# Graph-attention layer in raw engine code: LayerNorm and projection prologue, byte-packed adjacency, split high/low fp16 sums over fp8 masks, and a general fallback branch

A Trainium2 kernel in raw Bass, reviewed for correctness before it was run.

## The reference

~~~python
import numpy as np
import jax
import jax.numpy as jnp
def _softmax(x, axis=-1):
    return jax.nn.softmax(x, axis=axis)
def _gelu(x):
    return jax.nn.gelu(x, approximate=True)
def _silu(x):
    return jax.nn.silu(x)
def _sigmoid(x):
    return jax.nn.sigmoid(x)
def _layernorm(x, axis=-1, eps=1e-05):
    m = jnp.mean(x, axis=axis, keepdims=True)
    v = jnp.var(x, axis=axis, keepdims=True)
    return (x - m) / jnp.sqrt(v + eps)
def _scatter_add(tgt, idx, src, axis=0):
    return tgt.at[idx].add(src)
def _segment_sum(src, seg, n):
    return jax.ops.segment_sum(src, seg, n)
kernel_name = 'mk_adj_preln_d1_adj_r2_d7ee50'
def setup_inputs(seed: int=0):
    np.random.seed(seed)
    _w = jnp.asarray
    def _rec_inputs():
        import jax
        import jax.numpy as jnp
        _gk = jax.random.key(seed)
        x = -0.000929 + 1 * jax.random.normal(jax.random.fold_in(_gk, 1), (4096, 128), jnp.float32)
        _a = jax.random.bernoulli(jax.random.fold_in(_gk, 2), 0.000976562, (4096, 4096))
        _a = jnp.logical_or(_a, jnp.swapaxes(_a, -1, -2))
        _a = jnp.logical_or(_a, jnp.eye(4096, dtype=bool))
        adj = _a.astype(jnp.int32)
        return (x, adj)
    x, adj = _rec_inputs()
    def _L0_gnn_setup():
        import jax, jax.numpy as jnp
        import numpy as np
        N = 4096
        IN_F = 128
        OUT_F = 128
        ALPHA = 0.2
        NEG_INF = -9000000000000000.0
        key = jax.random.key(seed)
        k1, k2, k3, k4, k5 = jax.random.split(key, 5)
        mole_out = jax.random.normal(k1, (N, IN_F), dtype=jnp.float32)
        adj = jax.random.randint(k2, (N, N), 0, 2, dtype=jnp.int32)
        W = jax.random.normal(k3, (IN_F, OUT_F), dtype=jnp.float32) / np.sqrt(IN_F)
        a1 = jax.random.normal(k4, (OUT_F,), dtype=jnp.float32) / np.sqrt(2 * OUT_F)
        a2 = jax.random.normal(k5, (OUT_F,), dtype=jnp.float32) / np.sqrt(2 * OUT_F)
        return {'mole_out': mole_out, 'adj': adj, 'W': W, 'a1': a1, 'a2': a2}
    _L0_gnn_all = _L0_gnn_setup()
    _L0_gnn_in = {k: v for k, v in _L0_gnn_all.items() if k in ('W', 'a1', 'a2')}
    del _L0_gnn_all
    return {'x': x, 'adj': adj, 'L0_gnn_W': _L0_gnn_in['W'], 'L0_gnn_a1': _L0_gnn_in['a1'], 'L0_gnn_a2': _L0_gnn_in['a2']}
def reference(x, adj, L0_gnn_W, L0_gnn_a1, L0_gnn_a2):
    import jax
    import jax.numpy as jnp
    def _L0_gnn_ref(mole_out, adj, W, a1, a2):
        import jax, jax.numpy as jnp
        import numpy as np
        N = 4096
        IN_F = 128
        OUT_F = 128
        ALPHA = 0.2
        NEG_INF = -9000000000000000.0
        Wh = mole_out @ W
        s1 = Wh @ a1
        s2 = Wh @ a2
        e = jax.nn.leaky_relu(s1[:, None] + s2[None, :], negative_slope=ALPHA)
        att = jnp.where(adj > 0, e, NEG_INF)
        att = jax.nn.softmax(att, axis=1)
        h_prime = att @ Wh
        return jax.nn.elu(h_prime)
    h = jnp.maximum(_layernorm(x, axis=-1), 0.0)
    x = x + _L0_gnn_ref(h, adj, L0_gnn_W, L0_gnn_a1, L0_gnn_a2)
    return x
_drawn_inputs = setup_inputs
def setup_inputs(seed=0):
    import zlib
    import numpy as np
    out = dict(_drawn_inputs(seed))
    spreads = {}
    factors = {}
    for name, (base, spread) in spreads.items():
        noise = np.random.default_rng([zlib.crc32(name.encode()), seed]).standard_normal(out[name].shape)
        drawn = base * np.exp(spread * noise) if base else spread * noise
        out[name] = jnp.asarray(drawn.astype(out[name].dtype))
    for name, factor in factors.items():
        out[name] = (out[name] * factor).astype(out[name].dtype)
    return out
~~~

## The kernel

A first version; none has passed the check yet.

The kernel computes `x + elu(softmax(mask(leaky_relu(s1+s2))) @ Wh)` without building the 4096×4096 score matrix. Because `exp(leaky_relu(u))` factorises on each side of zero, every row needs only two masked sums. Edges are packed as bytes, transposed four at a time as fp32 words, split by the sign of `s1+s2`, and used as fp8 stationary operands against high and low fp16 halves of `Wh*F`. A device-computed `flag` selects this path when the spread of `s2` and the column norms of `W` permit; otherwise an ordinary masked softmax runs.

~~~python
import concourse.bass as bass
from concourse import mybir
from contextlib import ExitStack
def build(nc, x, adj, W, a1, a2, out):
    f32, i32 = mybir.dt.float32, mybir.dt.int32
    f16, u8, i8, fp8 = mybir.dt.float16, mybir.dt.uint8, mybir.dt.int8, mybir.dt.float8e4
    ALU = mybir.AluOpType
    ACT = mybir.ActivationFunctionType
    AX = mybir.AxisListType
    N, D = x.shape
    P = 128
    B = 4
    G = N // (P * B)
    S = G * B
    GC = P * B
    H = 2
    HC = N // H
    HG = G // H
    HS = S // H
    GH = B * H
    C = D + 1
    TILES = B
    ALPHA = 0.2
    NEG_INF = -9000000000000000.0
    EPS = 1e-5
    SPREAD = 8.0
    EDGE = 8
    DEN_SCALE = 2.0 ** 14
    WH_SCALE = 2.0 ** 11
    SSQ_MIN, SSQ_MAX = 1e-30, 1e30
    x_v = x.rearrange("(w p b) d -> p w (b d)", p=P, b=B)
    out_v = out.rearrange("(w p b) d -> w p (b d)", p=P, b=B)
    adj_v = adj.rearrange("(w p b) j -> w b p j", p=P, b=B)
    ctx = ExitStack()
    with ctx:
        def sb(name, shape, dt):
            return ctx.enter_context(nc.sbuf_tensor(name, shape, dt))
        def sem(name):
            return ctx.enter_context(nc.semaphore(name))
        x_sb = sb("x_sb", [P, S, D], f32)
        T_mem = sb("T_mem", [P, 2 * N], f32)
        hT = T_mem[:, 0:N].rearrange("p (s q) -> p s q", q=P)
        T8 = T_mem[:, :].bitcast(i8).rearrange("p (r w i b) -> p r w i b", r=2, w=G, b=B)
        T32 = T_mem[:, :].bitcast(i32).rearrange("p (r w i) -> p r w i", r=2, w=G)
        s1row = sb("s1row", [P, N], f32)
        WhM = sb("WhM", [P, S * C], f32)
        Wh = WhM[:, :].rearrange("p (s c) -> p s c", c=C)
        part = WhM[:, 0:2064].rearrange("p (s a c) -> p s a c", s=B, a=2)
        both = WhM[:, 2064:3096].rearrange("p (s c) -> p s c", s=B)
        num = WhM[:, 3096:3612].rearrange("p (s c) -> p s c", s=B)
        hp = WhM[:, 3612:4124].rearrange("p (s d) -> p s d", s=B)
        YA = sb("YA", [P, S, 2 * C], f16)
        YB = sb("YB", [P, S, 2 * C], f16)
        adj_sb = sb("adj_sb", [P, TILES, N], i32)
        V = sb("V", [P, H, HC], u8)
        AT = sb("AT", [P, H, HG, P], i32)
        BT = sb("BT", [P, H, HG, P], i32)
        scratch = sb("scratch", [P, 4 * B * C], f32)
        h_sb = scratch[:, 0:2 * GC].rearrange("p (r s d) -> p r s d", r=2, s=B)
        prodA = scratch[:, 0:2 * B * C].rearrange("p (r s c) -> p r s c", r=2, s=B)
        prodB = scratch[:, 2 * B * C:4 * B * C].rearrange("p (r s c) -> p r s c", r=2, s=B)
        eneg = scratch[:, 0:GC].rearrange("p (s d) -> p s d", s=B)
        res = scratch[:, GC:2 * GC].rearrange("p (s d) -> p s d", s=B)
        ident = sb("ident", [P, P], f32)
        ones = sb("ones", [P, P], f32)
        Wext = sb("Wext", [P, D + 2], f32)
        W_sb = sb("W_sb", [P, D], f32)
        wtmp = sb("wtmp", [P, D], f32)
        a_sb = sb("a_sb", [P, 2, D], f32)
        warep = sb("warep", [P, 2, P], f32)
        norm = sb("norm", [P, D], f32)
        unscale = sb("unscale", [P, D], f32)
        half = sb("half", [P, D], f32)
        minushalf = sb("minushalf", [P, S], f32)
        minusone = sb("minusone", [P, B], f32)
        stats = sb("stats", [P, S, 6], f32)
        mv = sb("mv", [P, S, 2], f32)
        veps = sb("veps", [P, S], f32)
        rstd = sb("rstd", [P, S], f32)
        nmr = sb("nmr", [P, S], f32)
        hsum = sb("hsum", [P, G], f32)
        hsum1 = sb("hsum1", [P, 1], f32)
        hsumrep = sb("hsumrep", [P, P], f32)
        meanS = sb("meanS", [P, C], f32)
        s12 = sb("s12", [P, S, 2], f32)
        mm = sb("mm", [P, 2], f32)
        mmT = sb("mmT", [2, 1], f32)
        mmD = sb("mmD", [2, 2], f32)
        mmB = sb("mmB", [P, 2], f32)
        sF = sb("sF", [P, S], f32)
        u08 = sb("u08", [P, 2, S], f32)
        F1 = sb("F1", [P, S], f32)
        F2 = sb("F2", [P, S], f32)
        E = sb("E", [P, 2, S], f32)
        ssq_lim = sb("ssq_lim", [P, 2], f32)
        ok = sb("ok", [P, 4], f32)
        flag = sb("flag", [P, 1], i32)
        nonei = sb("nonei", [P, B], f32)
        zm = sb("zm", [P, C], f32)
        rec = sb("rec", [P, B], f32)
        g_adj = adj_sb[:, 0, :]
        g_e = adj_sb[:, 1, :].bitcast(f32)
        g_m = adj_sb[:, 2, :].bitcast(f32)
        g_s2row = adj_sb[:, 3, :].bitcast(f32)
        g_PT = YA[:, :, :].rearrange("p s c -> p (s c)")[:, 0:4 * GC].bitcast(f32).rearrange(
            "p (r c) -> p r c", r=2)
        g_hp = scratch[:, 2 * GC:3 * GC].rearrange("p (s d) -> p s d", s=B)
        g_nmax = sb("g_nmax", [P, 1], f32)
        g_den = sb("g_den", [P, 1], f32)
        g_rec = sb("g_rec", [P, 1], f32)
        def bank(name):
            return ctx.enter_context(nc.psum_tensor(name, [P, 512], f32))
        TP = [bank("TP0"), bank("TP1")]
        PA = [bank("PA0"), bank("PA1")]
        PB = [bank("PB0"), bank("PB1")]
        PS12 = bank("PS12")
        PMISC = bank("PMISC")
        NX = 4
        x_loaded = [sem(f"x_loaded{i}") for i in range(NX)]
        w_loaded = sem("w_loaded")
        a_loaded = sem("a_loaded")
        adj_loaded = [sem(f"adj_loaded{i}") for i in range(TILES)]
        consts_set = sem("consts_set")
        ident_ready = sem("ident_ready")
        wsq_ready = sem("wsq_ready")
        ssq_done = sem("ssq_done")
        ssq_read = sem("ssq_read")
        norm_ready = sem("norm_ready")
        scale_step = sem("scale_step")
        wa_step = sem("wa_step")
        wext_ready = sem("wext_ready")
        stats_done = sem("stats_done")
        mv_done = sem("mv_done")
        veps_ready = sem("veps_ready")
        rstd_ready = sem("rstd_ready")
        nmr_ready = sem("nmr_ready")
        h_ready = sem("h_ready")
        h_transposed = sem("h_transposed")
        hT_ready = sem("hT_ready")
        wh_done = sem("wh_done")
        wh_stored = sem("wh_stored")
        row_done = sem("row_done")
        row_stored = sem("row_stored")
        hsum_step = sem("hsum_step")
        mean_done = sem("mean_done")
        mean_ready = sem("mean_ready")
        s12_ready = sem("s12_ready")
        mm_step = sem("mm_step")
        mm_transposed = sem("mm_transposed")
        mm_spread = sem("mm_spread")
        mmB_ready = sem("mmB_ready")
        exps_in = sem("exps_in")
        exps_ready = sem("exps_ready")
        ok_step = sem("ok_step")
        flag_ready = sem("flag_ready")
        prodA_ready = sem("prodA_ready")
        prodB_ready = sem("prodB_ready")
        highA_ready = sem("highA_ready")
        highB_ready = sem("highB_ready")
        ya_ready = sem("ya_ready")
        yb_ready = sem("yb_ready")
        signs_ready = sem("signs_ready")
        v_ready = sem("v_ready")
        v_transposed = sem("v_transposed")
        bt_ready = sem("bt_ready")
        at_ready = sem("at_ready")
        half_summed = sem("half_summed")
        part_ready = sem("part_ready")
        end_step = sem("end_step")
        both_ready = sem("both_ready")
        neg_ready = sem("neg_ready")
        eneg_ready = sem("eneg_ready")
        res_ready = sem("res_ready")
        out_stored = sem("out_stored")
        g_row_done = sem("g_row_done")
        g_row_stored = sem("g_row_stored")
        g_loaded = sem("g_loaded")
        g_step = sem("g_step")
        g_p_ready = sem("g_p_ready")
        g_transposed = sem("g_transposed")
        g_pt_ready = sem("g_pt_ready")
        g_summed = sem("g_summed")
        g_end_step = sem("g_end_step")
        g_neg_ready = sem("g_neg_ready")
        g_eneg_ready = sem("g_eneg_ready")
        g_res_ready = sem("g_res_ready")
        g_stored = sem("g_stored")
        def slots(w):
            return slice(w * B, (w + 1) * B)
        def per_slot(a, n):
            return a.unsqueeze(2).to_broadcast([P, B, n])
        def fp8_slot(words, b):
            return words.bitcast(fp8).rearrange("p (i b) -> p i b", b=B)[:, :, b]
        block = ctx.enter_context(nc.Block())
        @block.sync
        def _(sp):
            for i in range(NX):
                n = G // NX
                sp.dma_start(x_sb[:, i * S // NX:(i + 1) * S // NX, :].rearrange("p (w b) d -> p w (b d)", b=B),
                             x_v[:, i * n:(i + 1) * n, :]).then_inc(x_loaded[i], 16)
            for t in range(TILES):
                sp.dma_start(adj_sb[:, t, :], adj_v[0, t]).then_inc(adj_loaded[t], 16)
            sp.wait_ge(flag_ready, 1)
            usual = sp.value_load(flag[0:1, 0:1], min_val=0, max_val=1)
            with sp.If(usual > 0):
                with sp.Fori(1, G) as w:
                    for b in range(B):
                        sp.wait_ge(v_ready, w * GH - GH + H * (b + 1))
                        sp.dma_start(adj_sb[:, b, :], adj_v[w, b]).then_inc(adj_loaded[b], 16)
                    sp.wait_ge(res_ready, w)
                    sp.dma_start(out_v[w - 1], res.rearrange("p s d -> p (s d)")).then_inc(out_stored, 16)
                sp.wait_ge(res_ready, G)
                sp.dma_start(out_v[G - 1], res.rearrange("p s d -> p (s d)")).then_inc(out_stored, 16)
                sp.wait_ge(out_stored, 16 * G)
            with sp.Else():
                for t in range(TILES):
                    sp.wait_ge(adj_loaded[t], 16)
                with sp.Fori(0, G) as w:
                    for b in range(B):
                        sp.wait_ge(g_step, w * (B * 5) + b * 5)
                        sp.dma_start(g_adj, adj_v[w, b]).then_inc(g_loaded, 16)
                    sp.wait_ge(g_res_ready, w * B + B)
                    sp.dma_start(out_v[w], res.rearrange("p s d -> p (s d)")).then_inc(g_stored, 16)
                sp.wait_ge(g_stored, 16 * G)
        @block.gpsimd
        def _(pool):
            pool.memset(ones[:, :], 1.0).then_inc(consts_set, 1)
            pool.memset(half[:, :], 0.5).then_inc(consts_set, 1)
            pool.memset(minushalf[:, :], -0.5).then_inc(consts_set, 1)
            pool.memset(minusone[:, :], -1.0).then_inc(consts_set, 1)
            pool.memset(Wh[:, :, D:C], DEN_SCALE).then_inc(consts_set, 1)
            pool.memset(meanS[:, D:C], DEN_SCALE).then_inc(consts_set, 1)
            pool.memset(ident[:, :], 0.0).then_inc(consts_set, 1)
            pool.wait_ge(consts_set, 7)
            pool.affine_select(out=ident[:, :], in_=ident[:, :], compare_op=ALU.not_equal, fill=1.0,
                               base=0, pattern=[[-1, P]], channel_multiplier=1).then_inc(ident_ready, 1)
            pool.wait_ge(ssq_read, 1)
            pool.tensor_tensor(norm[:, :], norm[:, :], half[:, :], ALU.pow).then_inc(norm_ready, 1)
            n = S // NX
            for i in range(NX):
                q = slice(i * n, (i + 1) * n)
                pool.wait_ge(veps_ready, i + 1)
                pool.tensor_tensor(rstd[:, q], veps[:, q], minushalf[:, q], ALU.pow).then_inc(rstd_ready, 1)
            pool.wait_ge(flag_ready, 1)
            usual = pool.value_load(flag[0:1, 0:1], min_val=0, max_val=1)
            with pool.If(usual > 0):
                pool.wait_ge(exps_ready, 3)
                pool.wait_ge(wh_stored, G)
                pool.wait_ge(h_transposed, G)
                for w in range(G):
                    if w >= 2:
                        pool.wait_ge(yb_ready, w - 1)
                    pool.tensor_tensor(prodB[:, w % 2], Wh[:, slots(w), :], per_slot(F2[:, slots(w)], C),
                                       ALU.mult).then_inc(prodB_ready, 1)
                    pool.wait_ge(highB_ready, w + 1)
                    pool.wait_ge(prodB_ready, w + 1)
                    pool.tensor_tensor(YB[:, slots(w), C:2 * C], prodB[:, w % 2], YB[:, slots(w), 0:C],
                                       ALU.subtract).then_inc(yb_ready, 1)
                pool.wait_ge(mean_ready, 1)
                END = 9
                with pool.Fori(0, G) as w:
                    e = w * END
                    pool.wait_ge(part_ready, w * (2 * B) + 2 * B)
                    pool.wait_ge(res_ready, w)
                    pool.tensor_tensor(both, part[:, :, 0, :], part[:, :, 1, :], ALU.add).then_inc(both_ready, 1)
                    pool.wait_ge(both_ready, w + 1)
                    pool.tensor_tensor(num, both[:, :, 0:C], both[:, :, C:2 * C], ALU.add).then_inc(end_step, 1)
                    pool.wait_ge(end_step, e + 1)
                    pool.tensor_scalar(nonei[:, :], num[:, :, D], 0.0, None, ALU.is_equal).then_inc(end_step, 1)
                    pool.wait_ge(end_step, e + 2)
                    pool.tensor_tensor(both[:, :, 0:C], meanS[:, :].unsqueeze(1).to_broadcast([P, B, C]),
                                       per_slot(nonei[:, :], C), ALU.mult).then_inc(end_step, 1)
                    pool.wait_ge(end_step, e + 3)
                    pool.tensor_tensor(num, num, both[:, :, 0:C], ALU.add).then_inc(end_step, 1)
                    pool.wait_ge(end_step, e + 4)
                    pool.tensor_tensor(rec[:, :], num[:, :, D], minusone[:, :], ALU.pow).then_inc(end_step, 1)
                    pool.wait_ge(end_step, e + 5)
                    pool.tensor_tensor(hp, num[:, :, 0:D], per_slot(rec[:, :], D), ALU.mult).then_inc(end_step, 1)
                    pool.wait_ge(end_step, e + 6)
                    pool.tensor_tensor(hp, hp, unscale[:, :].unsqueeze(1).to_broadcast([P, B, D]),
                                       ALU.mult).then_inc(end_step, 1)
                    pool.wait_ge(end_step, e + 7)
                    pool.tensor_scalar(eneg, hp, 0.0, None, ALU.min).then_inc(neg_ready, 1)
                    pool.wait_ge(neg_ready, w + 1)
                    pool.tensor_scalar(hp, hp, 0.0, -1.0, ALU.max, ALU.add).then_inc(end_step, 1)
                    pool.wait_ge(end_step, e + 8)
                    pool.tensor_tensor(hp, hp, x_sb[:, bass.ds(w * B, B), :], ALU.add).then_inc(end_step, 1)
                    pool.wait_ge(end_step, e + 9)
                    pool.wait_ge(eneg_ready, w + 1)
                    pool.wait_ge(out_stored, w * 16)
                    pool.tensor_tensor(res, hp, eneg, ALU.add).then_inc(res_ready, 1)
        @block.vector
        def _(dve):
            dve.wait_ge(w_loaded, 16)
            dve.tensor_tensor(wtmp[:, :], W_sb[:, :], W_sb[:, :], ALU.mult).then_inc(wsq_ready, 1)
            dve.wait_ge(a_loaded, 32)
            dve.wait_ge(consts_set, 7)
            for a in range(2):
                if a:
                    dve.wait_ge(wa_step, 2)
                dve.tensor_tensor(hsumrep[:, :], W_sb[:, :], a_sb[:, a, :], ALU.mult).then_inc(wa_step, 1)
                dve.wait_ge(wa_step, 2 * a + 1)
                dve.tensor_reduce(Wext[:, D + a:D + a + 1], hsumrep[:, :], AX.X, ALU.add).then_inc(wa_step, 1)
            dve.wait_ge(wa_step, 4)
            for a in range(2):
                dve.tensor_scalar(warep[:, a, :], ones[:, :], Wext[:, D + a:D + a + 1], None,
                                  ALU.mult).then_inc(wext_ready, 1)
            dve.wait_ge(ssq_done, 1)
            dve.tensor_scalar(norm[:, :], PMISC[:, 0:D], SSQ_MIN, None, ALU.max).then_inc(ssq_read, 1)
            dve.tensor_reduce(ssq_lim[:, 0:1], PMISC[:, 0:D], AX.X, ALU.min).then_inc(ok_step, 1)
            dve.tensor_reduce(ssq_lim[:, 1:2], PMISC[:, 0:D], AX.X, ALU.max).then_inc(ok_step, 1)
            def row_stats(i):
                n = S // NX
                dve.wait_ge(x_loaded[i], 16)
                for s in range(i * n, (i + 1) * n):
                    dve.bn_stats(stats[:, s, :], x_sb[:, s, :]).then_inc(stats_done, 1)
                for s in range(i * n, (i + 1) * n):
                    dve.wait_ge(stats_done, s + 1)
                    dve.bn_aggr(mv[:, s, :], stats[:, s, :]).then_inc(mv_done, 1)
                dve.wait_ge(mv_done, (i + 1) * n)
                dve.tensor_scalar(veps[:, i * n:(i + 1) * n], mv[:, i * n:(i + 1) * n, 1], EPS, None,
                                  ALU.add).then_inc(veps_ready, 1)
            def row_shift(i):
                q = slice(i * (S // NX), (i + 1) * (S // NX))
                dve.wait_ge(rstd_ready, i + 1)
                dve.scalar_tensor_tensor(nmr[:, q], mv[:, q, 0], -1.0, rstd[:, q], ALU.mult,
                                         ALU.mult).then_inc(nmr_ready, 1)
            row_stats(0)
            dve.wait_ge(norm_ready, 1)
            dve.tensor_scalar(unscale[:, :].bitcast(i32), norm[:, :].bitcast(i32), 0x7F800000, None,
                              ALU.bitwise_and).then_inc(scale_step, 1)
            dve.wait_ge(scale_step, 1)
            dve.reciprocal(wtmp[:, :], unscale[:, :]).then_inc(scale_step, 1)
            dve.wait_ge(scale_step, 2)
            dve.scalar_tensor_tensor(Wext[:, 0:D], wtmp[:, :], WH_SCALE, W_sb[:, :], ALU.mult,
                                     ALU.mult).then_inc(wext_ready, 1)
            dve.tensor_scalar(unscale[:, :], unscale[:, :], DEN_SCALE / WH_SCALE, None,
                              ALU.mult).then_inc(scale_step, 1)
            row_shift(0)
            for i in range(1, NX):
                row_stats(i)
                row_shift(i)
            for w in range(G):
                dve.wait_ge(wh_done, w + 1)
                dve.tensor_copy(Wh[:, slots(w), 0:D], PA[w % 2][:, 0:B * D].rearrange(
                    "p (s d) -> p s d", s=B)).then_inc(wh_stored, 1)
                dve.wait_ge(row_done, w + 1)
                dve.tensor_copy(s1row[:, w * GC:(w + 1) * GC], PB[w % 2][:, :]).then_inc(row_stored, 1)
            dve.tensor_copy(s12[:, :, :], PS12[:, 0:2 * S].rearrange("p (s a) -> p s a", a=2)).then_inc(s12_ready, 1)
            dve.wait_ge(s12_ready, 1)
            dve.tensor_reduce(mm[:, 0:1], s12[:, :, 1], AX.X, ALU.max).then_inc(mm_step, 1)
            dve.tensor_reduce(mm[:, 1:2], s12[:, :, 1], AX.X, ALU.min, negate=True).then_inc(mm_step, 1)
            dve.wait_ge(mm_transposed, 1)
            dve.tensor_reduce(mmT[:, :], PMISC[0:2, 0:P], AX.X, ALU.max).then_inc(mm_step, 1)
            dve.wait_ge(mm_step, 3)
            dve.tensor_scalar(mmD[:, :], ident[0:2, 0:2], mmT[:, :], None, ALU.mult).then_inc(mm_step, 1)
            dve.wait_ge(mm_spread, 1)
            dve.tensor_copy(mmB[:, :], PMISC[:, 0:2]).then_inc(mmB_ready, 1)
            dve.wait_ge(mmB_ready, 1)
            dve.tensor_scalar(sF[:, :], s12[:, :, 1], mmB[:, 0:1], None, ALU.subtract).then_inc(exps_in, 1)
            dve.tensor_scalar(u08[:, 0, :], s12[:, :, 0], mmB[:, 0:1], 1.0 - ALPHA, ALU.add,
                              ALU.mult).then_inc(exps_in, 1)
            dve.wait_ge(exps_in, 2)
            dve.tensor_scalar(u08[:, 1, :], u08[:, 0, :], -1.0, 0.0, ALU.mult, ALU.min).then_inc(exps_in, 1)
            dve.wait_ge(exps_in, 3)
            dve.tensor_scalar(u08[:, 0, :], u08[:, 0, :], 0.0, None, ALU.min).then_inc(exps_in, 1)
            dve.tensor_tensor(ok[:, 0:1], mmB[:, 0:1], mmB[:, 1:2], ALU.add).then_inc(ok_step, 1)
            dve.wait_ge(ok_step, 3)
            dve.tensor_scalar(ok[:, 1:2], ok[:, 0:1], SPREAD, None, ALU.is_le).then_inc(ok_step, 1)
            dve.wait_ge(ok_step, 4)
            dve.scalar_tensor_tensor(ok[:, 2:3], ssq_lim[:, 0:1], SSQ_MIN, ok[:, 1:2], ALU.is_ge,
                                     ALU.mult).then_inc(ok_step, 1)
            dve.wait_ge(ok_step, 5)
            dve.scalar_tensor_tensor(flag[:, :], ssq_lim[:, 1:2], SSQ_MAX, ok[:, 2:3], ALU.is_le,
                                     ALU.mult).then_inc(flag_ready, 1)
            dve.wait_ge(hT_ready, G)
            dve.tensor_reduce(hsum1[:, :], hsum[:, :], AX.X, ALU.add).then_inc(hsum_step, 1)
            dve.wait_ge(hsum_step, 1)
            dve.tensor_scalar(hsumrep[:, :], ones[:, :], hsum1[:, :], 1.0 / N, ALU.mult,
                              ALU.mult).then_inc(hsum_step, 1)
            dve.wait_ge(mean_done, 1)
            dve.tensor_copy(meanS[:, 0:D], PMISC[:, 0:D]).then_inc(mean_ready, 1)
            dve.wait_ge(flag_ready, 1)
            usual = dve.value_load(flag[0:1, 0:1], min_val=0, max_val=1)
            with dve.If(usual > 0):
                def code_edges(w, b, hf):
                    dve.wait_ge(adj_loaded[b], w * 16 + 16)
                    dve.tensor_scalar(V[:, hf, :], adj_sb[:, b, hf * HC:(hf + 1) * HC], 0.0, float(EDGE),
                                      ALU.is_gt, ALU.mult).then_inc(v_ready, 1)
                for hf in range(H):
                    code_edges(0, 0, hf)
                dve.wait_ge(exps_ready, 2)
                dve.wait_ge(h_transposed, G)
                for w in range(G):
                    if w >= 2:
                        dve.wait_ge(ya_ready, w - 1)
                    dve.tensor_tensor(prodA[:, w % 2], Wh[:, slots(w), :], per_slot(F1[:, slots(w)], C),
                                      ALU.mult).then_inc(prodA_ready, 1)
                    dve.wait_ge(highA_ready, w + 1)
                    dve.wait_ge(prodA_ready, w + 1)
                    dve.tensor_tensor(YA[:, slots(w), C:2 * C], prodA[:, w % 2], YA[:, slots(w), 0:C],
                                      ALU.subtract).then_inc(ya_ready, 1)
                def group(w, last):
                    for r in range(GH):
                        b, hf = r // H, r % H
                        k = w * GH + r
                        words = TP[hf][:, :].bitcast(i32).rearrange("p (v i) -> p v i", v=HG)
                        dve.wait_ge(v_transposed, k + 1)
                        dve.wait_ge(signs_ready, w * S + (hf + 1) * HS)
                        signs = T32[:, w % 2, hf * HG:(hf + 1) * HG, b * P:(b + 1) * P]
                        dve.tensor_tensor(BT[:, hf], words, signs, ALU.bitwise_and).then_inc(bt_ready, 1)
                        if not (last and r + H >= GH):
                            code_edges(w + (r + H) // GH, (b + 1) % B, hf)
                        dve.wait_ge(bt_ready, k + 1)
                        dve.tensor_tensor(AT[:, hf], words, BT[:, hf], ALU.bitwise_xor).then_inc(at_ready, 1)
                with dve.Fori(0, G - 1) as w:
                    group(w, False)
                group(G - 1, True)
            with dve.Else():
                dve.wait_ge(adj_loaded[3], 16)
                for w in range(G):
                    dve.wait_ge(g_row_done, w + 1)
                    dve.tensor_copy(g_s2row[:, w * GC:(w + 1) * GC].rearrange("m (p b) -> m b p", b=B),
                                    PB[w % 2][:, :].rearrange("m (b p) -> m b p", b=B)).then_inc(g_row_stored, 1)
                dve.wait_ge(g_row_stored, G)
                dve.wait_ge(adj_loaded[1], 16)
                dve.wait_ge(adj_loaded[2], 16)
                with dve.Fori(0, G) as w:
                    for b in range(B):
                        k = w * B + b
                        s = bass.ds(w * B + b, 1)
                        g = k * 5
                        dve.wait_ge(g_p_ready, k)
                        dve.tensor_scalar(g_e, g_s2row, s12[:, s, 0], None, ALU.add).then_inc(g_step, 1)
                        dve.wait_ge(g_step, g + 1)
                        dve.scalar_tensor_tensor(g_e, g_e, ALPHA, g_e, ALU.mult, ALU.max).then_inc(g_step, 1)
                        dve.wait_ge(g_loaded, k * 16 + 16)
                        dve.wait_ge(g_transposed, k * G)
                        dve.tensor_scalar(g_m, g_adj, 0.0, -1.0, ALU.is_gt, ALU.add).then_inc(g_step, 1)
                        dve.wait_ge(g_step, g + 3)
                        dve.scalar_tensor_tensor(g_e, g_m, -NEG_INF, g_e, ALU.mult, ALU.add).then_inc(g_step, 1)
                        dve.wait_ge(g_step, g + 4)
                        dve.tensor_reduce(g_nmax[:, :], g_e, AX.X, ALU.max, negate=True).then_inc(g_step, 1)
                        for i in range(G):
                            dve.wait_ge(g_transposed, k * G + i + 1)
                            if i >= 2:
                                dve.wait_ge(g_summed, k * G + i - 1)
                            dve.tensor_copy(g_PT[:, i % 2, :], TP[i % 2][:, :]).then_inc(g_pt_ready, 1)
                        h = k * 5
                        dve.wait_ge(g_summed, k * G + G)
                        dve.tensor_scalar(g_rec[:, :], g_den[:, :], DEN_SCALE, None, ALU.mult).then_inc(g_end_step, 1)
                        dve.wait_ge(g_end_step, h + 1)
                        dve.reciprocal(g_rec[:, :], g_rec[:, :]).then_inc(g_end_step, 1)
                        dve.wait_ge(g_end_step, h + 2)
                        dve.scalar_tensor_tensor(g_hp[:, b, :], PA[0][:, 0:D], g_rec[:, :], unscale[:, :], ALU.mult,
                                                 ALU.mult).then_inc(g_end_step, 1)
                        dve.wait_ge(g_end_step, h + 3)
                        dve.tensor_scalar(eneg[:, b, :], g_hp[:, b, :], 0.0, None, ALU.min).then_inc(g_neg_ready, 1)
                        dve.wait_ge(g_neg_ready, k + 1)
                        dve.tensor_scalar(g_hp[:, b, :], g_hp[:, b, :], 0.0, -1.0, ALU.max,
                                          ALU.add).then_inc(g_end_step, 1)
                        dve.wait_ge(g_end_step, h + 4)
                        dve.tensor_tensor(g_hp[:, b, :], g_hp[:, b, :], x_sb[:, s, :].rearrange("p s d -> p (s d)"),
                                          ALU.add).then_inc(g_end_step, 1)
                        dve.wait_ge(g_end_step, h + 5)
                        dve.wait_ge(g_eneg_ready, k + 1)
                        if b == 0:
                            dve.wait_ge(g_stored, w * 16)
                        dve.tensor_tensor(res[:, b, :], g_hp[:, b, :], eneg[:, b, :],
                                          ALU.add).then_inc(g_res_ready, 1)
        @block.scalar
        def _(act):
            act.dma_start(W_sb[:, :], W[:, :]).then_inc(w_loaded, 16)
            act.dma_start(a_sb[:, 0, :], a1.partition_broadcast(P)).then_inc(a_loaded, 16)
            act.dma_start(a_sb[:, 1, :], a2.partition_broadcast(P)).then_inc(a_loaded, 16)
            def store_hT(w):
                act.wait_ge(h_transposed, w + 1)
                act.activation(hT[:, slots(w), :], TP[w % 2][:, :].rearrange("p (s q) -> p s q", s=B), ACT.Copy,
                               accum_out=hsum[:, w:w + 1]).then_inc(hT_ready, 1)
            for w in range(G):
                act.wait_ge(nmr_ready, w * NX // G + 1)
                if w >= 2:
                    act.wait_ge(h_transposed, w - 1)
                for b in range(B):
                    s = w * B + b
                    act.activation(h_sb[:, w % 2, b, :], x_sb[:, s, :], ACT.Relu, bias=nmr[:, s:s + 1],
                                   scale=rstd[:, s:s + 1]).then_inc(h_ready, 1)
                if w:
                    store_hT(w - 1)
            store_hT(G - 1)
            act.wait_ge(exps_in, 2)
            act.activation(F1[:, :], sF[:, :], ACT.Exp).then_inc(exps_ready, 1)
            act.activation(F2[:, :], sF[:, :], ACT.Exp, scale=ALPHA).then_inc(exps_ready, 1)
            act.wait_ge(exps_in, 4)
            act.activation(E[:, :, :], u08[:, :, :], ACT.Exp).then_inc(exps_ready, 1)
            act.wait_ge(flag_ready, 1)
            usual = act.value_load(flag[0:1, 0:1], min_val=0, max_val=1)
            with act.If(usual > 0):
                def signs(w, first, last):
                    for s in range(first, last):
                        act.activation(T8[:, w % 2, s // B, :, s % B], s1row[:, bass.ds(w * GC, GC)], ACT.Sign,
                                       bias=s12[:, s, 1:2]).then_inc(signs_ready, 1)
                act.wait_ge(wh_done, G)
                act.wait_ge(row_stored, G)
                act.wait_ge(mean_done, 1)
                for w in range(G):
                    act.wait_ge(prodA_ready, w + 1)
                    act.activation(YA[:, slots(w), 0:C], prodA[:, w % 2], ACT.Copy).then_inc(highA_ready, 1)
                    act.wait_ge(prodB_ready, w + 1)
                    act.activation(YB[:, slots(w), 0:C], prodB[:, w % 2], ACT.Copy).then_inc(highB_ready, 1)
                    signs(0, w * B, (w + 1) * B)
                def scale_sums(w, b):
                    act.wait_ge(half_summed, w * GH + H * (b + 1))
                    s = bass.ds(w * B + b, 1)
                    act.activation(part[:, b, 0, :], PA[b % 2][:, 0:2 * C], ACT.Copy,
                                   scale=E[:, 0, s]).then_inc(part_ready, 1)
                    act.activation(part[:, b, 1, :], PB[b % 2][:, 0:2 * C], ACT.Copy,
                                   scale=E[:, 1, s]).then_inc(part_ready, 1)
                def end_exp(w):
                    act.wait_ge(neg_ready, w + 1)
                    act.activation(eneg, eneg, ACT.Exp).then_inc(eneg_ready, 1)
                def group(w, first, last):
                    q = S // B
                    if not last:
                        act.wait_ge(bt_ready, w * GH)
                        signs(w + 1, 0, q)
                    for b in range(B - 1):
                        if not last:
                            signs(w + 1, (b + 1) * q, (b + 2) * q)
                        if b == 0:
                            act.wait_ge(both_ready, w)
                        scale_sums(w, b)
                        if b == 1 and not first:
                            end_exp(w - 1)
                    scale_sums(w, B - 1)
                group(0, True, False)
                with act.Fori(1, G - 1) as w:
                    group(w, False, False)
                group(G - 1, False, True)
                end_exp(G - 1)
            with act.Else():
                with act.Fori(0, G) as w:
                    for b in range(B):
                        k = w * B + b
                        act.wait_ge(g_step, k * 5 + 5)
                        act.activation(g_m, g_e, ACT.Exp, bias=g_nmax[:, :],
                                       accum_out=g_den[:, :]).then_inc(g_p_ready, 1)
                        act.wait_ge(g_neg_ready, k + 1)
                        act.activation(eneg[:, b, :], eneg[:, b, :], ACT.Exp).then_inc(g_eneg_ready, 1)
        @block.tensor
        def _(pe):
            pe.wait_ge(consts_set, 7)
            pe.wait_ge(wsq_ready, 1)
            nc.tensor.matmul(PMISC[:, 0:D], ones[:, :], wtmp[:, :], start=True, stop=True).then_inc(ssq_done, 1)
            pe.wait_ge(ident_ready, 1)
            def turn_h(w):
                pe.wait_ge(h_ready, (w + 1) * B)
                if w >= 2:
                    pe.wait_ge(hT_ready, w - 1)
                for b in range(B):
                    t = nc.tensor.transpose(TP[w % 2][:, b * P:(b + 1) * P], h_sb[:, w % 2, b, :], ident[:, :])
                t.then_inc(h_transposed, 1)
            def project(w):
                pe.wait_ge(hT_ready, w + 1)
                pe.wait_ge(wext_ready, 3)
                if w >= 2:
                    pe.wait_ge(wh_stored, w - 1)
                    pe.wait_ge(row_stored, w - 1)
                for b in range(B):
                    s = w * B + b
                    nc.tensor.matmul(PA[w % 2][:, b * D:(b + 1) * D], hT[:, s, :], Wext[:, 0:D],
                                     start=True, stop=True)
                    t = nc.tensor.matmul(PS12[:, 2 * s:2 * s + 2], hT[:, s, :], Wext[:, D:D + 2],
                                         start=True, stop=True)
                t.then_inc(wh_done, 1)
                nc.tensor.matmul(PB[w % 2][:, :], warep[:, 0, :], hT[:, slots(w), :].rearrange("p s q -> p (s q)"),
                                 start=True, stop=True).then_inc(row_done, 1)
            turn_h(0)
            for w in range(G):
                if w + 1 < G:
                    turn_h(w + 1)
                project(w)
            pe.wait_ge(mm_step, 2)
            pe.wait_ge(ok_step, 2)
            nc.tensor.transpose(PMISC[0:2, 0:P], mm[:, :], ident[:, :]).then_inc(mm_transposed, 1)
            pe.wait_ge(mm_step, 4)
            nc.tensor.matmul(PMISC[:, 0:2], ones[0:2, :], mmD[:, :], start=True, stop=True).then_inc(mm_spread, 1)
            pe.wait_ge(hsum_step, 2)
            pe.wait_ge(mmB_ready, 1)
            nc.tensor.matmul(PMISC[:, 0:D], hsumrep[:, :], Wext[:, 0:D], start=True, stop=True).then_inc(mean_done, 1)
            pe.wait_ge(flag_ready, 1)
            usual = pe.value_load(flag[0:1, 0:1], min_val=0, max_val=1)
            with pe.If(usual > 0):
                def turn_words(k, hf):
                    pe.wait_ge(v_ready, k + 1)
                    for v in range(HG):
                        t = nc.tensor.transpose(TP[hf][:, v * P:(v + 1) * P],
                                                V[:, hf, v * GC:(v + 1) * GC].bitcast(f32), ident[:, :])
                    t.then_inc(v_transposed, 1)
                def group(w, last):
                    for r in range(GH):
                        b, hf = r // H, r % H
                        k = w * GH + r
                        pe.wait_ge(bt_ready, k + 1)
                        pe.wait_ge(at_ready, k + 1)
                        if 0 < b and hf == 0:
                            pe.wait_ge(part_ready, w * (2 * B) + 2 * b - 2)
                        for v in range(HG):
                            g = hf * HG + v
                            if b == 0:
                                pe.wait_ge(ya_ready, g + 1)
                                pe.wait_ge(yb_ready, g + 1)
                            for j in range(B):
                                first, end = (g == 0 and j == 0), (g == G - 1 and j == B - 1)
                                nc.tensor.matmul(PA[b % 2][:, 0:2 * C], fp8_slot(AT[:, hf, v, :], j),
                                                 YA[:, g * B + j, :], start=first, stop=end)
                                t = nc.tensor.matmul(PB[b % 2][:, 0:2 * C], fp8_slot(BT[:, hf, v, :], j),
                                                     YB[:, g * B + j, :], start=first, stop=end)
                        t.then_inc(half_summed, 1)
                        if not (last and r + H >= GH):
                            turn_words(k + H, hf)
                    if not last:
                        pe.wait_ge(part_ready, w * (2 * B) + 2 * B - 2)
                pe.wait_ge(hT_ready, G)
                pe.wait_ge(wh_stored, G)
                pe.wait_ge(row_stored, G)
                turn_words(0, 0)
                turn_words(1, 1)
                with pe.Fori(0, G - 1) as w:
                    group(w, False)
                group(G - 1, True)
            with pe.Else():
                for w in range(G):
                    pe.wait_ge(row_stored, G)
                    if w >= 2:
                        pe.wait_ge(g_row_stored, w - 1)
                    nc.tensor.matmul(PB[w % 2][:, :], warep[:, 1, :], hT[:, slots(w), :].rearrange(
                        "p s q -> p (s q)"), start=True, stop=True).then_inc(g_row_done, 1)
                with pe.Fori(0, G) as w:
                    for b in range(B):
                        k = w * B + b
                        pe.wait_ge(g_p_ready, k + 1)
                        pe.wait_ge(g_pt_ready, k * G)
                        pe.wait_ge(g_end_step, k * 5)
                        pe.wait_ge(wh_stored, G)
                        def turn(i):
                            if i >= 2:
                                pe.wait_ge(g_pt_ready, k * G + i - 1)
                            cols = g_m[:, i * GC:(i + 1) * GC].rearrange("i (q c) -> i q c", c=B)
                            for j in range(B):
                                t = nc.tensor.transpose(TP[i % 2][:, j * P:(j + 1) * P], cols[:, :, j], ident[:, :])
                            t.then_inc(g_transposed, 1)
                        turn(0)
                        for i in range(G):
                            if i + 1 < G:
                                turn(i + 1)
                            pe.wait_ge(g_pt_ready, k * G + i + 1)
                            for j in range(B):
                                t = nc.tensor.matmul(PA[0][:, 0:D], g_PT[:, i % 2, j * P:(j + 1) * P],
                                                     Wh[:, i * B + j, 0:D], start=(i == 0 and j == 0),
                                                     stop=(i == G - 1 and j == B - 1))
                            t.then_inc(g_summed, 1)
def kernel(x, adj, L0_gnn_W, L0_gnn_a1, L0_gnn_a2):
    import numpy as np
    import concourse.bacc as bacc
    from concourse import mybir
    from concourse.bass_utils import run_bass_kernel_spmd
    nc = bacc.Bacc("TRN2", target_bir_lowering=False, num_devices=1)
    arrays, args = {}, []
    for name, a in (("x", x), ("adj", adj), ("W", L0_gnn_W), ("a1", L0_gnn_a1), ("a2", L0_gnn_a2)):
        a = np.ascontiguousarray(a)
        arrays[f"in_{name}"] = a
        args.append(nc.dram_tensor(f"in_{name}", a.shape, mybir.dt.from_np(a.dtype), kind="ExternalInput").ap())
    out = nc.dram_tensor("out", x.shape, mybir.dt.float32, kind="ExternalOutput").ap()
    build(nc, *args, out)
    r = run_bass_kernel_spmd(nc, [arrays], core_ids=[0])
    return r.results[0]["out"]
~~~

## The check

The check is the build for the chip, then a run in the instruction-level simulator with its race detector on. The run must end, and the outputs must be finite and agree with the reference within bounds. The ways it can end:

A. it passes
B. a data race: two accesses to the same memory (SBUF, PSUM or DRAM) that nothing orders, a PSUM bank conflict among them
C. a semaphore race: a wait that different increments can meet, or an increment or clear that is not ordered with a wait and can change what the wait sees
D. deadlock or hang: instructions wait on each other for ever, whether the build finds the cycle, the simulator stops, or the run times out
E. NaN or inf turns up in an output or on the way
F. wrong values: finite, but they differ from the reference by more than the check allows
G. a read of memory that was never written or still holds another tile's data, or an access out of bounds
H. the build refuses the kernel: no space, an operand or instruction that the hardware rules do not allow, or a check of the builder such as low-precision accumulation
I. the chip stops the program with an error

## The review, before the run

**SBUF space.** The large tensors take 201,152 bytes per partition: `x_sb` 16,384, `T_mem` 32,768, `s1row` 16,384, `WhM`/`YA`/`YB` 16,512 each, `adj_sb` 65,536, `V`/`AT`/`BT` 12,288, `scratch` 8,256. The small ones add about 10.5 KB, so roughly 212,100 with 32-byte padding. The Trainium skill (SBUF — State Buffer) leaves about 208 KiB, which is 212,992. It fits by under 1 KB. PSUM uses exactly eight banks.

**Byte trick.** A single edge makes a word such as 0x00000008, a subnormal fp32. This survives only if the transpose moves bits; the Trainium skill (PSUM — Partial Sum Buffer) says transposes write the input dtype uncast. 0x08 is finite in fp8 and its scale cancels against the denominator. `Sign` gives 0x01, 0x00 or 0xFF, so the AND keeps 0x08 only for negative `s1+s2`, and XOR leaves the rest.

**Layouts.** Column j = w·512+p·4+b gives word p, byte b, slot 4w+b. This matches `T8[..., s // B, :, s % B]`, bias `s12[:, s, 1:2]` and `YA[:, g * B + j, :]`. Row i = b·128+q matches `s1row` and `b * P:(b + 1) * P`.

**V, TP, AT, BT.** `code_edges` for index k+2 follows `wait_ge(v_transposed, k + 1)`. `turn_words(k + H, hf)` follows `bt_ready` and `at_ready` k+1. Rewriting `BT`/`AT` at k waits for a transpose that PE issued after the matmuls of k-2. Safe.

**T_mem.** `hT` is overwritten by signs only after `wh_done` G, `row_stored` G and `mean_done`. The parity buffer is reused after `bt_ready` w·8. The count `w * S + (hf + 1) * HS` matches 32 increments per group.

**PA/PB.** b=1 waits w·8, b=2 waits w·8+2, b=3 waits w·8+4, and the group tail waits w·8+6. Each is the reader of the same bank two steps earlier. Each bank holds one accumulation group, with `start` at g=0, j=0.

**WhM aliases.** `part` is written after `half_summed` 2. PE reaches that only after `ya_ready` 8 and `yb_ready` 8, so all reads of `Wh` are done. ACT reuses `part` after `both_ready` w.

**scratch.** `prodA` waits `h_transposed` G; `eneg`/`res` come after `part_ready`. `prodB` starts at word 1032, beyond `h_sb`.

**E.** ACT never waits on its own `exps_ready`, but pool waits 3, then `yb_ready`, PE and `half_summed` order the read.

**PMISC.** `ok_step` 2, `mm_step` 4 and `mmB_ready` separate its successive uses.

**Counts.** `end_step` gets nine per trip, equal to `END`. SP waits `w * GH - GH + H * (b + 1)`, exactly both halves of the previous tile. `out_stored` has one DMA in flight.

**Deadlock.** SP holds group w+1 loads behind `res_ready` w. That needs `end_exp(w-1)` in ACT group w after `scale_sums(w, 1)`, which needs only group w adjacency, already loaded. No cycle. The last group omits its two look-ahead steps on both DVE and PE.

**Semaphores.** Each has one source engine or one set of DMAs, and all waits are monotone. Partial DMA counts are never used.

**Numerics.** Scaled `Wh` is below 2·11.32·2048 ≈ 46,400, inside fp16; the low half restores precision. `F1` is at least e^-8 on this path. Expected `s2` spread is about 3, so the flag should be 1. The diagonal keeps the denominator positive.

**Least trust.** The builder's acceptance of the unusual operands: the loop-indexed pointer `scale=E[:, 0, s]`, `ALU.pow` on GpSimd, fp8 stationary with fp16 moving, and the thin SBUF margin. Nothing in the code shows these to be refused.

Chances: A 0.62, B 0.06, C 0.03, D 0.04, E 0.03, F 0.06, G 0.02, H 0.13, I 0.01.

Forecast: A.

## The result

The version passed the check.

## Why

The version passed, so the places below held in one run. No earlier try and no run with a part left out is shown. Each statement about a slip is read from the code and was not run.

**Byte code.** `EDGE = 8` picks a bit that is 0 in +1 (0x01) and 1 in -1 (0xFF). `ALU.bitwise_and` with the sign bytes therefore keeps the edges with negative `s1+s2`, and `ALU.bitwise_xor` leaves the others. With `EDGE = 1`, both +1 and -1 would keep the bit, and the positive edges would go to the wrong sum.

**Mask buffers.** `BT` and `AT` for index k+2 are written after `dve.wait_ge(v_transposed, k + 1)`, evaluated at k+2. PE issues that transpose, `turn_words(k + H, hf)`, after the matmuls of index k. One wait thus covers both the new words and the last read of the old masks. Issuing the transpose before those matmuls would let DVE overwrite weights still in use.

**PSUM sums.** `PA` and `PB` alternate by `b % 2`. Before b = 1, 2, 3 PE waits for `part_ready` at 8w, 8w+2 and 8w+4, and at the group's end for 8w+6. Each value is the scaled copy out of the same two banks two tiles earlier. A count lower by 2 would let `start=first` overwrite sums that ACT had not read.

**Aliases.** `part`, `both`, `num` and `hp` lie on `Wh`. The first write to `part` needs `half_summed` 2, and PE reaches that only after `ya_ready` 8 and `yb_ready` 8. The signs of even groups lie on `hT`, and ACT first waits for `wh_done` G, `row_stored` G and `mean_done`.

**Two sign buffers.** `signs(w + 1, ...)` writes the parity that group w-1 read, after `act.wait_ge(bt_ready, w * GH)`. For w of 1 or more an earlier wait already implies this one: `scale_sums(w - 1, B - 1)` waits for `half_summed` 8w, and PE gives that after its own wait for `bt_ready` 8w.

**Progress.** In code order, SP in trip w issues the four loads of group w and then waits for `res_ready` w. The final add for group w-1 needs `end_exp(w - 1)`, which ACT places in group w after `scale_sums(w, 1)`. That needs only loads SP has already issued. Had the `res_ready` wait stood before the loads, SP would wait for pool, pool for ACT, ACT for PE, PE for DVE, and DVE for SP's loads.

**Numbers.** Dividing each column of `W` by a power of two leaves its norm in [1, 2). `Wh` then stays below 2·11.32·2048, about 46,400, inside fp16. The low half in columns `C:2 * C` restores precision, and numerator and denominator share the mask's scale.

**Space.** The tensors sum to 211,688 bytes per partition before any padding, and the build placed them.

The value of `flag` is not printed. The inputs suggest an `s2` spread of about 3, below `SPREAD = 8.0`, so the usual branch most likely ran. If so, the fallback was built but its values and waits were not exercised. The pass also does not show how near any bound the output came.

## On a chip

The edge words can be subnormal fp32 patterns such as 0x00000008, and the design needs the fp32 transpose to carry those bits unchanged. The Trainium skill (PSUM — Partial Sum Buffer) says transposes write the input dtype uncast, but it gives no measurement of subnormal words through that path. The accuracy of `ALU.pow` on GpSimd and of fp8 by fp16 products on silicon rests on nothing shown, and the speed is also open.

## The review in hindsight

The forecast was right. A step worth keeping is the deadlock argument: "which needs only group w adjacency, already loaded". It follows the waits from SP's `res_ready` to ACT's `end_exp` and the loads, without naming the steps through pool, PE and DVE, and closes on the order of lines in SP's loop. The `PA`/`PB` counts and the `WhM` alias argument were worked with actual semaphore values, and they agree with the code.

There is one real gap. The review does not trace the `Else` branches: none of the `g_` semaphores is counted, and the aliases `g_PT`, `g_hp`, `g_e`, `g_m` and `g_s2row` go unmentioned. It estimated that the flag would be 1, which makes the omission small for the run. The build still had to accept those instructions, and the review did not say that this part was left unchecked.

The operands named as least trusted were accepted. The space estimate was sound: the sum before padding is 211,688 bytes, so the margin was thin, as stated.

## What to carry to other kernels

Where one buffer serves two lives, find the waits that the second writer passes and check that together they imply every read and every write of the first life, through every engine in between. Where a bank or tile alternates by parity, write each wait count beside the reader two steps back. Where a store for one trip sits in the same loop as the next loads, check that nothing the store waits for needs a load placed after it. A pass shows the values only of the branch that the inputs took.
